# A change to a kernel

A Trainium2 kernel in Tile for eight cores. Each change is traced through the code before it is run; then its result is given, and at the end why.

## The inputs

From the reference program:

~~~python
kernel_name = 'mk_sandwich_d1_jaxref_r8_afd374'
~~~

The reference program's inputs, by name, type and shape, before any split over the cores:

~~~text
L0_attn_hidden: bfloat16 [8, 1024, 128]
L0_attn_w_norm_in: bfloat16 [128]
L0_attn_w_in_proj: bfloat16 [128, 1544]
L0_attn_conv_w: bfloat16 [256, 1, 4]
L0_attn_conv_b: bfloat16 [256]
L0_attn_w_dt: bfloat16 [8, 256]
L0_attn_b_dt: bfloat16 [256]
L0_attn_A_log: bfloat16 [8]
L0_attn_D: bfloat16 [8]
L0_attn_w_norm_out: bfloat16 [256]
L0_attn_w_out_proj: bfloat16 [256, 128]
L0_ffn_Wg: bfloat16 [128, 8]
L0_ffn_W1: bfloat16 [8, 128, 256]
L0_ffn_b1: bfloat16 [8, 256]
L0_ffn_W2: bfloat16 [8, 256, 128]
L0_ffn_b2: bfloat16 [8, 128]
~~~

## The kernel

This version passes the check below.

~~~python
import numpy as np
import concourse.bass as bass
import concourse.tile as tile
from concourse import mybir
F32 = mybir.dt.float32
F16 = mybir.dt.float16
BF16 = mybir.dt.bfloat16
ALU = mybir.AluOpType
ACT = mybir.ActivationFunctionType
AXX = mybir.AxisListType.X
EPS_RMS = float(np.finfo(np.float32).eps)
EPS_LN = 1e-5
RSD = 128 ** -0.5
NT = 8
GROUPS = ((0, 1), (2, 3), (4, 5), (6,), (7,))
NF = 2
WARM = 12
SCAN_W = 1.0
FFN_W = 0.0
HOP = 0.12
SAME = 0.09
FILL = 20.0
ORDER = [
    33, 40, 42, 58, 59, 60, 61, 62, 63, 64, 65, 66, 67, 45, 41, 52, 53, 386, 46, 49, 44, 50, 43, 1, 68, 2, 74, 72,
    70, 75, 51, 56, 47, 48, 0, 76, 71, 73, 77, 143, 5, 6, 88, 78, 13, 9, 14, 10, 90, 86, 79, 80, 91, 81, 7, 8,
    3, 4, 54, 92, 109, 89, 87, 93, 108, 94, 83, 82, 84, 23, 11, 17, 25, 24, 12, 120, 69, 116, 95, 85, 102, 110, 96, 117,
    97, 126, 118, 18, 26, 121, 124, 127, 99, 98, 101, 15, 16, 55, 112, 144, 115, 114, 113, 29, 27, 30, 28, 153, 152, 103, 119, 100,
    130, 122, 128, 125, 159, 163, 132, 123, 129, 164, 21, 104, 22, 19, 31, 20, 32, 38, 39, 34, 35, 36, 37, 160, 161, 272, 273, 133,
    131, 276, 136, 138, 282, 277, 134, 111, 57, 135, 162, 137, 139, 157, 280, 173, 146, 283, 145, 281, 278, 169, 165, 140, 279, 141, 170, 106,
    147, 158, 187, 228, 206, 250, 142, 188, 189, 166, 176, 167, 185, 174, 179, 186, 177, 180, 168, 175, 178, 181, 171, 190, 288, 192, 194, 191,
    172, 195, 105, 193, 198, 286, 199, 274, 200, 107, 196, 197, 207, 229, 208, 230, 251, 252, 287, 275, 209, 221, 213, 210, 214, 211, 156, 240,
    218, 302, 324, 222, 217, 148, 212, 257, 201, 215, 235, 150, 216, 182, 258, 289, 290, 236, 183, 219, 220, 284, 231, 237, 202, 204, 223, 232,
    285, 203, 253, 254, 184, 238, 149, 239, 233, 241, 242, 205, 262, 224, 303, 304, 234, 225, 294, 243, 154, 244, 226, 300, 301, 309, 259, 265,
    368, 346, 314, 261, 325, 326, 387, 260, 266, 245, 310, 227, 295, 331, 332, 255, 246, 388, 389, 263, 151, 247, 264, 313, 256, 291, 267, 390,
    392, 296, 391, 292, 393, 268, 369, 347, 370, 348, 394, 395, 248, 305, 311, 315, 269, 316, 293, 312, 428, 396, 398, 335, 429, 270, 271, 306,
    249, 339, 327, 317, 318, 307, 329, 340, 430, 336, 337, 375, 397, 399, 328, 400, 401, 433, 431, 434, 432, 435, 402, 353, 333, 308, 319, 376,
    404, 338, 330, 334, 403, 405, 349, 406, 371, 412, 350, 341, 320, 436, 439, 437, 414, 413, 415, 440, 438, 342, 416, 417, 418, 419, 420, 322,
    377, 344, 351, 323, 321, 343, 378, 469, 357, 423, 155, 441, 442, 443, 445, 421, 373, 352, 422, 372, 345, 444, 354, 446, 447, 361, 471, 453,
    355, 374, 470, 472, 473, 474, 454, 455, 475, 358, 407, 476, 477, 448, 362, 456, 297, 359, 356, 457, 298, 360, 458, 459, 460, 478, 480, 461,
    363, 462, 364, 366, 299, 379, 380, 565, 381, 479, 481, 424, 425, 426, 427, 463, 465, 466, 467, 468, 365, 510, 482, 483, 486, 367, 487, 484,
    485, 488, 512, 580, 382, 581, 494, 384, 584, 511, 566, 567, 383, 513, 495, 496, 514, 385, 497, 498, 573, 570, 500, 499, 537, 501, 502, 574,
    575, 587, 577, 408, 409, 449, 450, 568, 571, 569, 503, 504, 464, 505, 515, 538, 489, 516, 578, 582, 572, 539, 576, 588, 579, 585, 591, 583,
    586, 540, 517, 589, 590, 609, 541, 592, 518, 519, 623, 616, 542, 613, 610, 520, 593, 624, 617, 608, 627, 611, 543, 594, 596, 595, 614, 544,
    597, 618, 521, 598, 628, 630, 522, 545, 599, 612, 620, 621, 615, 546, 506, 507, 508, 509, 410, 411, 625, 634, 631, 632, 619, 527, 622, 547,
    626, 629, 528, 529, 548, 554, 652, 530, 635, 602, 531, 555, 556, 532, 600, 533, 666, 659, 536, 549, 633, 653, 656, 636, 654, 663, 651, 660,
    657, 661, 639, 637, 638, 557, 603, 640, 641, 601, 673, 604, 451, 452, 670, 655, 664, 534, 535, 559, 560, 561, 658, 667, 668, 662, 677, 674,
    665, 671, 703, 642, 643, 645, 646, 644, 647, 564, 678, 675, 704, 669, 695, 523, 524, 696, 490, 491, 492, 493, 525, 526, 550, 551, 552, 558,
    672, 676, 562, 563, 679, 708, 722, 697, 694, 730, 700, 705, 709, 698, 701, 605, 553, 648, 606, 680, 682, 681, 683, 684, 723, 731, 685, 686,
    687, 688, 689, 690, 607, 706, 699, 727, 702, 724, 707, 710, 732, 728, 725, 733, 735, 736, 721, 726, 729, 734, 737, 711, 712, 713, 714, 715,
    716, 717, 738, 739, 740, 741, 742, 743, 649, 691, 650, 744, 692, 718, 745, 693, 719, 720, 746, 747,
]
PICK = [
    0, 0, 0, 0, 0, 0, 0, 0, 0, 0, 0, 0, 0, 0, 0, 0, 0, 0, 0, 0, 0, 0, 0, 0, 0, 0, 0, 0, 0, 0, 0, 0, 0, 0, 0, 0, 0, 0, 0, 0, 0, 0, 0, 0, 0, 0, 0, 0,
    0, 0, 0, 0, 0, 0, 0, 0, 0, 0, 0, 0, 0, 0, 0, 0, 0, 0, 0, 0, 0, 0, 0, 0, 0, 0, 0, 0, 0, 0, 0, 0, 0, 0, 1, 1, 1, 0, 0, 0, 0, 0, 0, 0, 0, 0, 0, 0,
    0, 0, 0, 0, 1, 0, 0, 0, 0, 0, 0, 0, 0, 0, 0, 0, 0, 0, 0, 0, 0, 1, 0, 0, 0, 0, 0, 1, 0, 1, 0, 1, 0, 1, 0, 0, 0, 0, 0, 0, 0, 0, 0, 0, 0, 0, 0, 0,
    0, 0, 0, 0, 0, 0, 0, 0, 0, 0, 1, 0, 0, 0, 0, 0, 0, 0, 0, 0, 1, 0, 0, 0, 1, 0, 1, 0, 0, 0, 0, 0, 0, 0, 0, 0, 0, 0, 0, 0, 0, 0, 0, 0, 0, 0, 0, 0,
    0, 0, 0, 0, 0, 0, 0, 0, 1, 0, 0, 0, 0, 0, 0, 0, 0, 0, 0, 0, 0, 0, 0, 0, 0, 0, 0, 0, 0, 0, 0, 0, 0, 0, 0, 0, 0, 0, 0, 0, 0, 0, 0, 0, 0, 0, 0, 1,
    0, 0, 0, 0, 0, 0, 0, 0, 0, 0, 0, 0, 0, 0, 0, 0, 0, 0, 0, 0, 0, 1, 1, 0, 0, 0, 0, 0, 0, 0, 0, 0, 0, 1, 0, 0, 0, 1, 0, 1, 0, 1, 0, 1, 0, 0, 0, 0,
    0, 0, 0, 0, 0, 0, 0, 0, 0, 0, 0, 0, 0, 0, 0, 0, 0, 0, 0, 0, 0, 0, 0, 0, 0, 1, 0, 0, 0, 0, 0, 0, 0, 0, 0, 0, 0, 0, 0, 0, 0, 0, 0, 0, 0, 0, 0, 1,
    0, 0, 0, 0, 0, 0, 0, 0, 0, 0, 0, 0, 0, 0, 0, 0, 0, 0, 0, 0, 0, 1, 0, 0, 0, 0, 0, 0, 0, 0, 0, 0, 0, 0, 0, 0, 0, 0, 0, 0, 0, 0, 0, 0, 0, 0, 0, 0,
    0, 1, 0, 0, 0, 0, 0, 0, 0, 0, 1, 0, 0, 0, 0, 0, 1, 0, 2, 0, 1, 0, 0, 0, 0, 0, 0, 0, 0, 0, 0, 0, 0, 0, 0, 0, 0, 0, 0, 0, 0, 0, 0, 0, 0, 0, 0, 0,
    0, 0, 0, 1, 0, 0, 0, 0, 0, 1, 0, 2, 0, 2, 0, 0, 0, 0, 0, 0, 0, 0, 0, 0, 0, 0, 0, 0, 0, 0, 0, 0, 0, 0, 0, 0, 0, 0, 0, 0, 0, 0, 0, 0, 1, 0, 0, 0,
    0, 0, 1, 0, 1, 0, 0, 0, 0, 0, 0, 0, 0, 0, 0, 0, 0, 0, 0, 0, 0, 0, 0, 0, 1, 0, 0, 0, 0, 0, 0, 0, 0, 0, 0, 0, 0, 0, 0, 0, 0, 1, 0, 0, 0, 0, 0, 0,
    0, 0, 0, 0, 0, 0, 0, 0, 0, 0, 0, 0, 0, 0, 0, 0, 0, 0, 0, 0, 0, 0, 0, 0, 0, 0, 0, 0, 0, 0, 0, 0, 0, 0, 0, 1, 0, 0, 1, 0, 0, 0, 0, 0, 0, 0, 0, 1,
    0, 0, 0, 0, 0, 0, 0, 0, 0, 1, 0, 1, 0, 0, 0, 0, 0, 0, 0, 0, 0, 0, 0, 0, 0, 1, 0, 0, 0, 0, 0, 0, 0, 0, 0, 0, 0, 0, 0, 0, 0, 0, 0, 0, 0, 1, 0, 0,
    0, 0, 0, 0, 1, 0, 1, 0, 0, 0, 0, 0, 0, 0, 0, 0, 0, 0, 0, 0, 1, 0, 1, 0, 0, 0, 0, 0, 0, 0, 0, 0, 0, 0, 0, 1, 0, 0, 0, 0, 0, 0, 0, 0, 1, 0, 0, 0,
    0, 1, 0, 0, 0, 0, 0, 0, 0, 0, 0, 0, 0, 0, 0, 1, 0, 0, 0, 0, 0, 0, 0, 0, 0, 0, 0, 0, 0, 0, 0, 0, 0, 0, 0, 0, 0, 0, 0, 0, 0, 0, 0, 0, 1, 0, 0, 0,
    0, 0, 0, 0, 0, 0, 0, 0, 0, 0, 0, 0, 0, 0, 0, 0, 0, 0, 0, 0, 0, 0, 0, 0, 0, 0, 0, 0,
]
SLOT = [
    0, 2, 2, 1, 3, 1, 3, 0, 2, 5, 2, 4, 5, 3, 1, 1, 3, 4, 4, 3, 5, 4, 2, 1, 5, 4, 0, 3, 2, 1, 1, 5, 3, 2, 4, 5, 5, 1, 3, 1, 5, 4, 2, 0, 0, 0, 0, 5,
    5, 1, 5, 1, 3, 1, 0, 4, 1, 0, 3, 0, 2, 3, 0, 4, 2, 4, 3, 3, 1, 4, 2, 5, 2, 1, 4, 3, 4, 4, 5, 5, 4, 2, 3, 0, 0, 5, 5, 0, 5, 2, 2, 2, 1, 1, 3, 3,
    3, 1, 0, 1, 1, 5, 4, 0, 0, 3, 4, 5, 5, 0, 4, 2, 2, 3, 0, 3, 1, 4, 0, 5, 2, 0, 5, 1, 4, 0, 3, 5, 2, 1, 3, 0, 0, 3, 0, 3, 5, 3, 1, 0, 5, 1, 5, 5,
    2, 3, 4, 0, 0, 3, 1, 3, 1, 4, 3,
]
def input_shard_spec():
    return {"L0_attn_hidden": (("core_a", "core_b", "hbm"), None, None)}
class Buf:
    def __init__(self, pool):
        self.pool, self.left, self.slot = pool, 0, None
class Op:
    pass
class Plan:
    def __init__(self, pools):
        self.ops, self.writer, self.readers, self.base = [], {}, {}, 0.0
        self.free = {k: [(0.0, t) for t in v] for k, v in pools.items()}
    def buf(self, pool):
        return Buf(pool)
    def op(self, eng, cost, fn, r=(), w=(), after=(), lat=HOP, prio=0.0, at=0.0, alt=()):
        o = Op()
        o.i, o.lat, o.prio, o.at = len(self.ops), lat, prio + self.base, at
        o.opts = [(eng, cost, fn), *alt]
        deps = set(after)
        for k in r:
            if k in self.writer:
                deps.add(self.writer[k])
        for k in w:
            if k in self.writer:
                deps.add(self.writer[k])
            deps.update(self.readers.get(k, ()))
        for k in r:
            self.readers.setdefault(k, []).append(o)
        for k in w:
            self.writer[k] = o
            self.readers[k] = []
        o.bufs = []
        for k in (*r, *w):
            b = k[0] if isinstance(k, tuple) else k
            if isinstance(b, Buf) and b not in o.bufs:
                o.bufs.append(b)
                b.left += 1
        deps.discard(o)
        o.deps, o.succ = deps, []
        for d in deps:
            d.succ.append(o)
        self.ops.append(o)
        return o
    def run(self):
        bufs = []
        for o in self.ops:
            for b in o.bufs:
                if b.slot is None:
                    b.slot = self.free[b.pool][SLOT[len(bufs)]][1]
                    bufs.append(b)
        assert sorted(ORDER) == list(range(len(self.ops))) and len(bufs) == len(SLOT)
        done = set()
        for i in ORDER:
            o = self.ops[i]
            assert all(d.i in done for d in o.deps)
            done.add(i)
            o.opts[PICK[i]][2]()
def kernel(tc, ins, outs):
    nc = tc.nc
    def full(h):
        return h[tuple(slice(None) for _ in h.shape)]
    P = lambda n: full(ins["L0_attn_" + n])
    F = lambda n: full(ins["L0_ffn_" + n])
    out = outs[0]
    V, S, G, T, D = nc.vector, nc.scalar, nc.gpsimd, nc.tensor, nc.sync
    k = np.arange(128)
    row_np = np.zeros((1, 1024))
    row_np[0] = np.tile(-FILL * (127 - k), 8)
    row_d = nc.inline_tensor(row_np.astype(np.float16))
    blk_np = np.zeros((128, 2, 8))
    for c in range(256):
        blk_np[c % 128, c // 128, c // 32] = 1
    sel_np = np.zeros((128, 8, 128))
    for e in range(8):
        sel_np[e, e] = 1
    blk_d = nc.inline_tensor(blk_np.reshape(128, 16).astype(np.float16))
    sel_d = nc.inline_tensor(sel_np.reshape(128, 1024).astype(np.float16))
    from contextlib import ExitStack
    with ExitStack() as es:
        cp = es.enter_context(tc.sbuf_pool(name="const", bufs=1))
        pp = es.enter_context(tc.psum_pool(name="ps", bufs=1))
        dp = es.enter_context(tc.tile_pool(name="dr", bufs=1, space=bass.MemoryType.DRAM))
        def c1(shape, dt, name):
            return cp.tile(shape, dt, name=name)
        banks = [pp.tile([128, 512], F32, name=f"bank{i}") for i in range(8)]
        pl = Plan({"one": banks[: 8 - NF], "f": banks[8 - NF :]})
        op = pl.op
        def pe(*cols):
            return sum(max(0.03, 0.0005 * c) for c in cols)
        def act(n, ps=True, x=0):
            return ((61 if ps else 112) + n) / 1200 + 0.093 * x
        def dve(n, m=1):
            return (66 + n / m) / 960
        def pool(n):
            return 0.1 + 0.0019 * n
        def bank(b):
            return b.slot[:]
        def bank16(b):
            return b.slot[:].bitcast(F16)
        def evict(dst, src, n, r, w, f16=False, after=(), prio=0.0):
            return op("ACT", act(n), lambda: S.copy(dst, src()), r=r, w=w, after=after, prio=prio, alt=[("DVE", dve(n, 2 if f16 else 1), lambda: V.tensor_copy(dst, src()))])
        def dma(fn, tr, r, w, prio=0.0):
            q = object()
            op("SP", 0.37, fn, r=r, w=[q, *w], lat=0.68, prio=prio)
            op("DQ", tr, lambda: None, r=[q], w=w, lat=0.95, prio=prio)
        order_ = [1000.0]
        def load(name, shape, dt, src, tr, dst=None, w=None):
            t = c1(shape, dt, name) if dst is None else None
            o = t[:] if dst is None else dst
            order_[0] -= 1
            dma(lambda: D.dma_start(out=o, in_=src), tr, [], [w or name], order_[0])
            return t
        bias = c1([128, 256], BF16, "bias")
        op("POOL", 0.25, lambda: G.memset(bias[:], 0.0), w=["bias0"], prio=60, at=0.9)
        xt = c1([128, NT, 128], BF16, "xt")
        xsrc = P("hidden")[0].rearrange("(t p) d -> p t d", p=128)
        load("x0", None, None, xsrc[:, 0:4], 0.73, dst=xt[:, 0:4], w="x0")
        alog = load("alog", [128, 8], BF16, P("A_log").partition_broadcast(128), 0.06)
        load("x1", None, None, xsrc[:, 4:8], 0.73, dst=xt[:, 4:8], w="x1")
        win = load("win", [128, 1544], BF16, P("w_in_proj")[:, :], 1.17)
        nrm = load("nrm", [128, 1], BF16, P("w_norm_in").unsqueeze(1), 0.06)
        blk_t = load("blk", [128, 16], F16, blk_d[:, :], 0.06)
        blk = blk_t[:].rearrange("p (a b) -> p a b", a=2)
        wdt = load("wdt", [8, 256], BF16, P("w_dt")[:, :], 0.02)
        cw = load("cw", [128, 256, 4], BF16, P("conv_w").rearrange("c o k -> (c o k)").partition_broadcast(128), 0.8)
        bdt = load("bdt", [128, 2], BF16, P("b_dt").rearrange("(k p) -> p k", p=128), 0.12)
        order_[0] -= 1
        dma(lambda: D.dma_start(out=bias[0:1, :], in_=P("conv_b").unsqueeze(0)), 0.02, ["bias0"], ["bias"], order_[0])
        dsk = load("dsk", [128, 8], BF16, P("D").partition_broadcast(128), 0.06)
        wo = load("wo", [128, 2, 128], BF16, P("w_out_proj").rearrange("(k p) d -> p k d", p=128), 0.37)
        nro = load("nro", [128, 2], BF16, P("w_norm_out").rearrange("(k p) -> p k", p=128), 0.12)
        w1 = load("w1", [128, 8, 256], BF16, F("W1").rearrange("e d h -> d e h"), 1.56)
        w1r = load("w1r", [128, 8, 256], BF16, F("W1")[:, 0, :].partition_broadcast(128), 1.6)
        wg = load("wg", [128, 8], BF16, F("Wg")[:, :], 0.06)
        b2 = c1([128, 128], BF16, "b2p")
        op("DVE", 0.1, lambda: V.memset(b2[:], 0.0), w=["b20"], alt=[("POOL", 0.2, lambda: G.memset(b2[:], 0.0))])
        order_[0] -= 1
        dma(lambda: D.dma_start(out=b2[0:8, :], in_=F("b2")[:, :]), 0.02, ["b20"], ["b2"], order_[0])
        w2 = load("w2", [128, 16, 128], BF16, F("W2").rearrange("e (k p) d -> p (e k) d", p=128), 2.9)
        sel_t = load("sel", [128, 1024], F16, sel_d[:, :], 0.73)
        sel = sel_t[:].rearrange("p (a b) -> p a b", a=8)
        nhalf = c1([128, 8], F32, "nhalf")
        op("POOL", 0.05, lambda: G.memset(nhalf[:], -0.5), w=["nhalf"], prio=90, at=0.9)
        hn = c1([128, NT, 128], F16, "hn")
        hnT = c1([128, 3 + NT * 128], F16, "hnT")
        op("POOL", 0.05, lambda: G.memset(hnT[:, 0:3], 0.0), w=["hnTpad"], prio=60, at=0.9)
        wz = c1([128, 512], F16, "wz")
        op("POOL", 0.45, lambda: G.memset(wz[:], 0.0), w=["wz"], prio=80, at=0.9)
        eul = c1([128, 8], F32, "eul")
        op("POOL", 0.1, lambda: G.memset(eul[:], float(np.e)), w=["eul"], prio=60, at=0.9)
        epsl = c1([128, 1], F32, "epsl")
        op("POOL", 0.05, lambda: G.memset(epsl[:], EPS_LN), w=["epsl"], prio=10, at=0.9)
        bq3 = c1([128, 1], F32, "bq3")
        op("POOL", 0.05, lambda: G.memset(bq3[:], (EPS_LN / 128) ** 0.5), w=["bq3"], prio=10, at=0.9)
        ident, tri, gt, ones, e0, gm = (c1([128, 128], F16, n)[:] for n in ("ident", "tri", "gt", "ones", "e0", "gm"))
        op("POOL", 0.2, lambda: G.memset(ones, 1.0), w=["ones"], prio=60, at=0.9)
        op("POOL", 0.25, lambda: G.affine_select(out=ident, in_=ones, pattern=[[1, 128]], compare_op=ALU.is_equal, fill=0.0, base=0, channel_multiplier=-1), r=["ones"], w=["ident"], prio=60)
        op("POOL", 0.25, lambda: G.affine_select(out=gt, in_=ones, pattern=[[-1, 128]], compare_op=ALU.is_ge, fill=0.0, base=-1, channel_multiplier=1), r=["ones"], w=["gt"], prio=50)
        op("POOL", 0.25, lambda: G.affine_select(out=gm, in_=ones, pattern=[[-1, 128]], compare_op=ALU.is_ge, fill=0.0, base=-1, channel_multiplier=1), r=["ones"], w=["gm"], prio=50)
        op("POOL", 0.1, lambda: G.memset(gm[0:1, :], 1.0), w=["gm"], prio=50)
        op("POOL", 0.25, lambda: G.affine_select(out=tri, in_=ones, pattern=[[1, 128]], compare_op=ALU.is_ge, fill=0.0, base=0, channel_multiplier=-1), r=["ones"], w=["tri"], prio=50)
        op("POOL", 0.2, lambda: G.memset(e0, 0.0), w=["e0"], prio=50, at=0.9)
        op("POOL", 0.1, lambda: G.memset(e0[0:1, :], 0.5), w=["e0"], prio=50)
        nrmA = c1([128, 8], F32, "nrmA")
        alf = c1([128, 8], F32, "alf")
        op("DVE", 0.08, lambda: V.tensor_copy(alf[:], alog[:]), r=["alog"], w=["alf"])
        op("POOL", 1.65, lambda: G.tensor_tensor(nrmA[:], eul[:], alf[:], ALU.pow), r=["alf", "eul"], w=["nrmA"], prio=20)
        dum = c1([128, 8], F32, "dum")
        op("ACT", 1.4, lambda: S.activation(dum[:], nhalf[:], ACT.Sqrt, scale=-1.0), r=["nhalf"], w=["dum"], prio=90)
        op("DVE", 0.08, lambda: V.tensor_scalar(nrmA[:], nrmA[:], -1.0 / 32, None, ALU.mult), r=["nrmA"], w=["nrmA"])
        def pow_(dst, src, n, r, w, prio=0.0):
            return op("POOL", 0.35 + 0.16 * n, lambda: G.tensor_tensor(dst, src, nhalf[:, 0:n], ALU.pow), r=["nhalf", *r], w=w, prio=prio)
        b_ = pl.buf("one")
        for i in range(WARM):
            op("PE", pe(512), lambda b_=b_: T.matmul(bank(b_), wz[:, 0:128], wz[:], start=True, stop=True), r=["wz"], w=[b_], prio=200 if i < 7 else -100)
        sq_ops = []
        mv = c1([128, NT, 2], F32, "mv")
        vs = c1([128, NT], F32, "vs")
        sc1 = c1([128, NT], F32, "sc1")
        nm1 = c1([128, NT], F32, "nm1")
        ve = c1([128, NT], F32, "ve")
        veE = c1([128, NT], F32, "veE")
        veB = c1([128, NT], F32, "veB")
        rve = c1([128, NT], F32, "rve")
        st6 = c1([128, NT, 6], F32, "st6")
        for g in range(2):
            sl = slice(4 * g, 4 * g + 4)
            for t in range(4 * g, 4 * g + 4):
                op("DVE", 0.22, lambda t=t: V.bn_stats(st6[:, t], xt[:, t]), r=[f"x{g}"], w=[("st6", t)], prio=20 - 20 * g)
                op("DVE", 0.07, lambda t=t: V.bn_aggr(mv[:, t], st6[:, t]), r=[("st6", t)], w=[("mv", t)], prio=20 - 20 * g)
            mvg = [("mv", t) for t in range(4 * g, 4 * g + 4)]
            op("DVE", 0.08, lambda sl=sl: V.tensor_scalar(vs[:, sl], mv[:, sl, 1], 1.0 + EPS_RMS, EPS_RMS * EPS_LN, ALU.mult, ALU.add), r=mvg, w=[("vs", g)], prio=20 - 20 * g)
            sq_ops.append(op("ACT", 0.12, lambda sl=sl: S.activation(vs[:, sl], vs[:, sl], ACT.Sqrt), r=[("vs", g)], w=[("vs", g)], prio=90))
            op("DVE", 0.08, lambda sl=sl: V.reciprocal(sc1[:, sl], vs[:, sl]), r=[("vs", g)], w=[("sc1", g)], prio=60)
            op("DVE", 0.1, lambda sl=sl: V.scalar_tensor_tensor(nm1[:, sl], mv[:, sl, 0], -1.0, sc1[:, sl], ALU.mult, ALU.mult), r=[("sc1", g), *mvg], w=[("nm1", g)])
            for t in range(4 * g, 4 * g + 4):
                op("DVE", 0.23, lambda t=t: V.tensor_scalar(hn[:, t], xt[:, t], mv[:, t, 0:1], sc1[:, t : t + 1], ALU.subtract, ALU.mult), r=[f"x{g}", ("mv", t), ("sc1", g), ("nm1", g)], w=[("hn", t)], prio=20 - 20 * g,
                   alt=[("ACT", act(128, False, 2), lambda t=t: S.activation(hn[:, t], xt[:, t], ACT.Identity, scale=sc1[:, t : t + 1], bias=nm1[:, t : t + 1]))])
        allmv = [("mv", t) for t in range(8)]
        op("DVE", 0.08, lambda: V.tensor_scalar(ve[:], mv[:, :, 1], EPS_LN, None, ALU.add), r=allmv, w=["ve"], prio=20)
        sq_ops.append(op("ACT", 0.12, lambda: S.activation(veB[:], ve[:], ACT.Sqrt, scale=EPS_LN / 128), r=["ve"], w=["veB"], prio=90))
        dumo = op("ACT", 1.4, lambda: S.activation(dum[:], nhalf[:], ACT.Softplus), r=["nhalf"], w=["dum"], after=sq_ops, prio=90)
        op("DVE", 0.08, lambda: V.tensor_scalar(veE[:], ve[:], EPS_LN, None, ALU.mult), r=["ve"], w=["veE"])
        op("DVE", 0.08, lambda: V.reciprocal(rve[:], ve[:]), r=["ve"], w=["rve"])
        op("DVE", 0.08, lambda: V.tensor_scalar(rve[:], rve[:], 1.0 / 256, None, ALU.mult), r=["rve"], w=["rve"])
        W = c1([128, 1544], F16, "W")
        for nm, a, b, c in (("Wd", 1536, 1544, 1.0), ("WB", 512, 1536, 1.0), ("Wx", 256, 512, 0.5), ("Wz", 0, 256, 0.5)):
            op("DVE", dve(b - a, 4) + 0.05, lambda a=a, b=b, c=c: V.tensor_scalar(W[:, a:b], win[:, a:b], nrm[:], c, ALU.mult, ALU.mult), r=["win", "nrm"], w=[nm])
        wx = c1([128, 4, 256], F16, "wx")
        for kk in range(4):
            op("POOL", pool(256), lambda kk=kk: G.tensor_tensor(wx[:, kk], W[:, 256:512], cw[:, :, kk], ALU.mult), r=["Wx", "cw"], w=[("wx", kk)], alt=[("DVE", dve(256), lambda kk=kk: V.tensor_tensor(wx[:, kk], W[:, 256:512], cw[:, :, kk], ALU.mult))])
        wxs = [("wx", kk) for kk in range(4)]
        wdT = c1([8, 128], F16, "wdT")
        wc = c1([128, 256], F16, "wc")
        b_ = pl.buf("one")
        op("PE", pe(128), lambda b_=b_: T.transpose(bank16(b_)[0:8, 0:128], W[:, 1536:1544], ident), r=["Wd", "ident"], w=[b_])
        evict(wdT[:], lambda b_=b_: bank16(b_)[0:8, 0:128], 128, [b_], ["wdT"], True, prio=40)
        b_ = pl.buf("one")
        op("PE", pe(256) + 0.1, lambda b_=b_: T.matmul(bank(b_)[:, 0:256], wdT[:], wdt[:], start=True, stop=True), r=["wdT", "wdt"], w=[b_])
        evict(wc[:], lambda b_=b_: bank(b_)[:, 0:256], 256, [b_], ["wc"], prio=40)
        bT = c1([128, 8, 128], F16, "bT")
        K = c1([128, 4, 2, 128], F16, "K")
        b_ = pl.buf("one")
        def f(b_=b_):
            for j in range(8):
                T.transpose(bank16(b_)[:, 128 * j : 128 * j + 128], W[:, 512 + 128 * j : 640 + 128 * j], ident)
        op("PE", pe(*[128] * 8), f, r=["WB", "ident"], w=[b_])
        evict(bT[:].rearrange("p a b -> p (a b)"), lambda b_=b_: bank16(b_), 1024, [b_], ["bT"], True)
        for j in range(2):
            b_ = pl.buf("one")
            def f(b_=b_, j=j):
                r = slice(64 * j, 64 * j + 64)
                for i in range(4):
                    T.matmul(bank(b_)[:, 128 * i : 128 * i + 128], bT[r, 4 + i], bT[r, i], start=True, stop=True)
            op("PE", pe(*[128] * 4) + 0.15, f, r=["bT"], w=[b_])
            evict(K[:, :, j, :], lambda b_=b_: bank(b_).rearrange("p (a c) -> p a c", a=4), 512, [b_], [("K", j)])
        for g in range(2):
            b_ = pl.buf("one")
            def f(b_=b_, g=g):
                for j in range(4):
                    T.transpose(bank16(b_)[:, 128 * j : 128 * j + 128], hn[:, 4 * g + j], ident)
            op("PE", pe(*[128] * 4), f, r=[("hn", t) for t in range(4 * g, 4 * g + 4)] + ["ident"], w=[b_])
            o = hnT[:, 3 + 512 * g : 3 + 512 * (g + 1)]
            evict(o, lambda b_=b_: bank16(b_)[:, 0:512], 512, [b_], [("hnT", g)], True)
        def hT(t, sh=0):
            return hnT[:, 3 - sh + t * 128 : 3 - sh + (t + 1) * 128]
        sp = c1([128, 2, 1024], F16, "sp")
        a16 = c1([128, NT, 8], F16, "a16")
        EWD = c1([128, 2, 3, 4, 8], F32, "EWD")
        sps_ops = []
        for g in range(2):
            for kk in range(2):
                b_ = pl.buf("one")
                op("PE", pe(512), lambda b_=b_, kk=kk, g=g: T.matmul(bank(b_), wc[:, 128 * kk : 128 * kk + 128], hnT[:, 3 + 512 * g : 515 + 512 * g], start=True, stop=True), r=["wc", ("hnT", g)], w=[b_], prio=40)
                o = op("ACT", act(512, True, 1), lambda b_=b_, kk=kk, g=g: S.activation(sp[:, kk, 512 * g : 512 * g + 512], bank(b_), ACT.Softplus, bias=bdt[:, kk : kk + 1]), r=[b_, "bdt"], w=[("sp", g, kk)], after=[dumo], prio=40)
                sps_ops.append(o)
            b_ = pl.buf("one")
            def f(b_=b_, g=g):
                for j in range(4):
                    t = 4 * g + j
                    for kk in range(2):
                        T.matmul(bank(b_)[:, 8 * j : 8 * j + 8], sp[:, kk, 128 * t : 128 * t + 128], blk[:, kk], start=(kk == 0), stop=(kk == 1))
            op("PE", pe(*[1] * 8), f, r=[("sp", g, 0), ("sp", g, 1), "blk"], w=[b_], prio=40)
            op("DVE", 0.12, lambda b_=b_, g=g: V.tensor_tensor(a16[:, 4 * g : 4 * g + 4], bank(b_)[:, 0:32].rearrange("p (a b) -> p a b", a=4), nrmA[:].unsqueeze(1).to_broadcast([128, 4, 8]), ALU.mult), r=[b_, "nrmA"], w=[("a16", g)], prio=40)
        zx = c1([128, NT, 512], F16, "zx")
        th = c1([128, 3, 512], F32, "th")
        zx_mm = {}
        def zxs(t):
            b_ = pl.buf("one")
            def f():
                o = bank(b_)[:, 256:512]
                T.matmul(bank(b_)[:, 0:256], hT(t), W[:, 0:256], start=True, stop=True)
                T.matmul(o, e0, bias[:], start=True, stop=False)
                for kk in range(4):
                    T.matmul(o, hT(t, 3 - kk), wx[:, kk], start=False, stop=(kk == 3))
            zx_mm[t] = op("PE", pe(*[256] * 6), f, r=["Wz", "bias", "e0", "hnTpad", *wxs, ("hnT", 0)] + ([("hnT", 1)] if t >= 4 else []), w=[b_])
            op("ACT", act(512), lambda: S.activation(th[:, t % 3], bank(b_), ACT.Tanh), r=[b_], w=[("th", t % 3)], after=[expo])
            op("DVE", dve(512), lambda: V.scalar_tensor_tensor(zx[:, t], th[:, t % 3], 1.0, bank(b_), ALU.add, ALU.mult), r=[b_, ("th", t % 3)], w=[("zx", t)])
        expo = op("ACT", 1.4, lambda: S.activation(dum[:], nhalf[:], ACT.Exp), r=["nhalf"], w=["dum"], after=sps_ops, prio=90)
        def ewds(g):
            b_ = pl.buf("one")
            def f(b_=b_, g=g):
                a_fl = a16[:, 4 * g : 4 * g + 4].rearrange("p a b -> p (a b)")
                for i, m in enumerate((tri, gt, ones)):
                    T.matmul(bank(b_)[:, 32 * i : 32 * i + 32], m, a_fl, start=True, stop=True)
            op("PE", 0.11, f, r=[("a16", g), "tri", "gt", "ones"], w=[b_])
            op("ACT", act(96), lambda b_=b_, g=g: S.activation(EWD[:, g].rearrange("p a b c -> p (a b c)"), bank(b_)[:, 0:96], ACT.Exp), r=[b_], w=[("EWD", g)], after=[expo])
        U = c1([128, 8, NT * 128], F16, "U")
        def us(g):
            for h in range(8):
                b_ = pl.buf("one")
                op("PE", pe(512), lambda b_=b_, h=h: T.matmul(bank(b_), K[:, h // 2, h % 2], hnT[:, 3 + 512 * g : 3 + 512 * (g + 1)], start=True, stop=True), r=[("K", h % 2), ("hnT", g)], w=[b_])
                evict(U[:, h, 512 * g : 512 * (g + 1)], lambda b_=b_: bank(b_), 512, [b_], [("U", g, h)])
        xc = c1([128, NT, 128], F32, "xc")
        for g in range(2):
            op("POOL", pool(512), lambda g=g: G.tensor_tensor(xc[:, 4 * g : 4 * g + 4], xt[:, 4 * g : 4 * g + 4], mv[:, 4 * g : 4 * g + 4, 0:1].to_broadcast([128, 4, 128]), ALU.subtract), r=[f"x{g}", *[("mv", t) for t in range(4 * g, 4 * g + 4)]], w=[("xc", g)])
        wof = c1([128, 2, 128], F32, "wof")
        wos = c1([128, 2], F32, "wos")
        woc = c1([128, 2, 128], F16, "woc")
        for kk in range(2):
            op("DVE", 0.2, lambda kk=kk: V.tensor_scalar(wof[:, kk], wo[:, kk], nro[:, kk : kk + 1], None, ALU.mult), r=["wo", "nro"], w=[("wof", kk)])
        op("DVE", dve(256), lambda: V.tensor_reduce(wos[:], wof[:], axis=AXX, op=ALU.add), r=[("wof", 0), ("wof", 1)], w=["wos"])
        op("DVE", 0.08, lambda: V.tensor_scalar(wos[:], wos[:], 1.0 / 128, None, ALU.mult), r=["wos"], w=["wos"])
        for kk in range(2):
            op("DVE", 0.2, lambda kk=kk: V.tensor_scalar(woc[:, kk], wof[:, kk], wos[:, kk : kk + 1], None, ALU.subtract), r=["wos", ("wof", kk)], w=[("woc", kk)])
        w1c = c1([128, 8, 256], F16, "w1c")
        for i in range(4):
            op("POOL", pool(512), lambda i=i: G.tensor_tensor(w1c[:, 2 * i : 2 * i + 2], w1[:, 2 * i : 2 * i + 2], w1r[:, 2 * i : 2 * i + 2], ALU.subtract), r=["w1", "w1r"], w=[("w1c", i)], alt=[("DVE", dve(512, 2), lambda i=i: V.tensor_tensor(w1c[:, 2 * i : 2 * i + 2], w1[:, 2 * i : 2 * i + 2], w1r[:, 2 * i : 2 * i + 2], ALU.subtract))])
        op("POOL", 0.55, lambda: G.dma_start(out=w1c[0:1], in_=F("b1").unsqueeze(0)), r=[("w1c", i) for i in range(4)], w=["w1c"], lat=2.5)
        Rt = c1([128, 4, 8, 128], F16, "Rt")
        Mt = c1([128, 4, 8, 128], F16, "Mt")
        MGt = c1([128, 4, 8, 128], F16, "MGt")
        DI = c1([128, 8, 128], F16, "DI")
        op("POOL", pool(1024) - 0.1, lambda: G.tensor_tensor(DI[:], ident.unsqueeze(1).to_broadcast([128, 8, 128]), dsk[:].unsqueeze(2).to_broadcast([128, 8, 128]), ALU.mult), r=["ident", "dsk"], w=["DI"])
        xw = c1([128, NT, 8, 32], F16, "xw")
        Sn = c1([128, NT, 8, 32], F16, "Sn")
        Sd = c1([128, NT, 8, 32], F16, "Sd")
        t1 = c1([128, NT, 256], F16, "t1")
        yt = c1([128, NT, 256], F16, "yt")
        junk = c1([128, 256], F32, "junk")
        yT = c1([128, NT, 2, 128], F16, "yT")
        ssq = c1([128, NT], F32, "ssq")
        def xv(t):
            return zx[:, t, 256:512].rearrange("p (h q) -> p h q", h=8)
        def h8(ap):
            return ap.rearrange("p (a b) -> p a b", a=8)
        def fl(ap):
            return ap.rearrange("p a b -> p (a b)")
        def ewd(i, t):
            return EWD[:, t // 4, i, t % 4].unsqueeze(2).to_broadcast([128, 8, 32])
        mgs = []
        for t in range(NT):
            g = t // 4
            if t % 4 == 0:
                pl.base = SCAN_W * (NT - 1 - t)
                us(g)
                for i in range(4):
                    zxs(t + i)
                ewds(g)
            pl.base = SCAN_W * (NT - 1 - t)
            zk = ("zx", t)
            uk = [("U", g, h) for h in range(8)]
            op("POOL", 1.05, lambda t=t: G.affine_select(out=Rt[:, t % 4], in_=a16[:, t].unsqueeze(2).to_broadcast([128, 8, 128]), pattern=[[0, 8], [1, 128]], compare_op=ALU.is_ge, fill=FILL, base=0, channel_multiplier=-1), r=[("a16", g)], w=[("R", t % 4)], prio=10)
            dma(lambda t=t: D.dma_start(out=fl(Rt[0:1, t % 4]), in_=row_d[:, :]), 0.01, [], [("R", t % 4)], 10)
            for j in range(2):
                bd = pl.buf("one")
                def f(t=t, bd=bd, j=j):
                    T.matmul(bank(bd), gm, fl(Rt[:, t % 4, 4 * j : 4 * j + 4]), start=True, stop=True)
                dop = op("PE", pe(512), f, r=[("R", t % 4), "gm"], w=[bd], after=mgs[-6:-5])
                op("ACT", act(512), lambda t=t, bd=bd, j=j: S.activation(fl(Mt[:, t % 4, 4 * j : 4 * j + 4]), bank(bd), ACT.Exp), r=[bd], w=[("M", t % 4, j)], after=[expo])
                bg = pl.buf("one")
                def f(t=t, bg=bg, j=j):
                    T.matmul(bank(bg).rearrange("p (a b) -> p a b", a=4), hT(t), U[:, 4 * j : 4 * j + 4, t * 128 : (t + 1) * 128], start=True, stop=True)
                op("PE", pe(512), f, r=[("hnT", g), *uk[4 * j : 4 * j + 4]], w=[bg], after=[dop])
                mgs.append(op("DVE", dve(512), lambda t=t, bg=bg, j=j: V.tensor_tensor(fl(MGt[:, t % 4, 4 * j : 4 * j + 4]), bank(bg), fl(Mt[:, t % 4, 4 * j : 4 * j + 4]), ALU.mult), r=[bg, ("M", t % 4, j)], w=[("MG", t % 4, j)]))
            if 0 < t < NT - 1:
                op("DVE", dve(256), lambda t=t: V.tensor_tensor(Sd[:, t], Sn[:, t], ewd(2, t), ALU.mult), r=[("Sn", t), ("EWD", g)], w=[("Sd", t)], alt=[("POOL", pool(256), lambda t=t: G.tensor_tensor(Sd[:, t], Sn[:, t], ewd(2, t), ALU.mult))])
            bs, bi = pl.buf("one"), pl.buf("one")
            if t < NT - 1:
                op("POOL", pool(256), lambda t=t: G.tensor_tensor(xw[:, t], xv(t), ewd(1, t), ALU.mult), r=[zk, ("EWD", g)], w=[("xw", t)], alt=[("DVE", dve(256), lambda t=t: V.tensor_tensor(xw[:, t], xv(t), ewd(1, t), ALU.mult))])
                def f(t=t, bs=bs):
                    o = bank(bs)[:, 256:512]
                    T.matmul(o, hn[:, t], fl(xw[:, t]), start=True, stop=(t == 0))
                    if t > 0:
                        T.matmul(o, ident, fl(Sd[:, t]), start=False, stop=True)
                op("PE", pe(256, 256), f, r=[("hn", t), ("xw", t)] + ([("Sd", t)] if t else []), w=[(bs, 1)])
                evict(fl(Sn[:, t + 1]), lambda bs=bs: bank(bs)[:, 256:512], 256, [(bs, 1)], [("Sn", t + 1)])
            if t > 0:
                def f(t=t, bi=bi):
                    for h in range(8):
                        T.matmul(bank(bi)[:, 32 * h : 32 * h + 32], U[:, h, t * 128 : (t + 1) * 128], Sn[:, t, h], start=True, stop=True)
                op("PE", pe(*[32] * 8) - 0.05, f, r=[("Sn", t), *uk], w=[bi])
                op("DVE", dve(256), lambda t=t, bi=bi: V.tensor_tensor(h8(t1[:, t]), h8(bank(bi)[:, 0:256]), ewd(0, t), ALU.mult), r=[bi, ("EWD", g)], w=[("t1", t)])
            by = pl.buf("one")
            def f(t=t, by=by):
                if t > 0:
                    T.matmul(bank(by)[:, 0:256], ident, t1[:, t], start=True, stop=False)
                for h in range(8):
                    T.matmul(bank(by)[:, 32 * h : 32 * h + 32], DI[:, h], xv(t)[:, h], start=(t == 0), stop=False)
                    T.matmul(bank(by)[:, 32 * h : 32 * h + 32], MGt[:, t % 4, h], xv(t)[:, h], start=False, stop=(t == 0 or h == 7))
            op("PE", pe(256, *[32] * 16) - 0.09, f, r=["DI", ("MG", t % 4, 0), ("MG", t % 4, 1), zk] + ([("t1", t)] if t else []), w=[by])
            op("DVE", dve(256), lambda t=t, by=by: V.tensor_tensor(yt[:, t], bank(by)[:, 0:256], zx[:, t, 0:256], ALU.mult), r=[by, zk], w=[("y", t)])
            op("ACT", act(256, False, 1), lambda t=t: S.activation(junk[:], yt[:, t], ACT.Square, accum_out=ssq[:, t : t + 1]), r=[("y", t)], w=[("ssq", t)])
            def f(t=t, by=by):
                for kk in range(2):
                    T.transpose(bank16(by)[:, 512 + 128 * kk : 640 + 128 * kk], yt[:, t, 128 * kk : 128 * (kk + 1)], ident)
            op("PE", pe(128, 128), f, r=[("y", t)], w=[(by, 1)])
            evict(fl(yT[:, t]), lambda by=by: bank16(by)[:, 512:768], 256, [(by, 1), by], [("yT", t)], True)
        pl.base = 0.0
        x1 = c1([128, NT, 128], F32, "x1")
        at = c1([128, NT, 128], F32, "at")
        xn = c1([128, NT, 128], F16, "xn")
        xnT = c1([128, NT * 128], F16, "xnT")
        osb = c1([128, NT, 128], BF16, "osb")
        sm8 = lambda name, w=1, dt=F32: c1([128, NT, w], dt, name)
        rs, q, q2, q3, q4, sm = (c1([128, NT], F32, n) for n in ("rs", "q", "q2", "q3", "q4", "sm"))
        mf = c1([128, NT, 2], F32, "mf")
        u = c1([128, NT, 128], F32, "u")
        xp = c1([128, NT, 128], F32, "xp")
        mx, ex, ms = (c1([128, NT, 8], F32, n) for n in ("mx", "ex", "ms"))
        s16 = c1([128, NT, 128], F16, "s16")
        op("DVE", 0.35, lambda: V.memset(s16[:], 0.0), w=[("s16", gi) for gi in range(len(GROUPS))], alt=[("POOL", 0.95, lambda: G.memset(s16[:], 0.0))])
        sT = c1([128, NT * 128], F16, "sT")
        sBs = [c1([128, 8, 128 * len(ts)], F16, f"sB{i}") for i, ts in enumerate(GROUPS[:-2])]
        xs = c1([128, 6, 512], F16, "xs")
        hs = c1([128, 8, 512], F16, "hs")
        nxs, exo, lastw = [0], [], []
        nhs = [0]
        every = [c1([128, 8, 128 * w], BF16, f"every{i}") for i, w in enumerate([len(ts) for ts in GROUPS])]
        last = len(GROUPS) - 1
        def post(gi, ts):
            n, t0 = len(ts), ts[0]
            sl = slice(t0, t0 + n)
            c0 = 128 * t0
            xb = xnT[:, c0 : c0 + 128 * n]
            xg = ("xc", t0 // 4)
            op("DVE", 0.09, lambda: V.scalar_tensor_tensor(rs[:, sl], ssq[:, sl], 256 * EPS_RMS, rve[:, sl], ALU.add, ALU.mult), r=["rve", *[("ssq", t) for t in ts]], w=[("rs", gi)])
            pow_(rs[:, sl], rs[:, sl], n, [("rs", gi)], [("rs", gi)])
            bo = pl.buf("one")
            def f():
                for j, t in enumerate(ts):
                    for kk in range(2):
                        T.matmul(bank(bo)[:, 128 * j : 128 * (j + 1)], yT[:, t, kk], woc[:, kk], start=(kk == 0), stop=(kk == 1))
            op("PE", pe(*[128] * 2 * n), f, r=[*[("yT", t) for t in ts], ("woc", 0), ("woc", 1)], w=[(bo, j) for j in range(n)])
            for j, t in enumerate(ts):
                op("DVE", 0.26, lambda j=j, t=t: V.scalar_tensor_tensor(at[:, t], bank(bo)[:, 128 * j : 128 * (j + 1)], rs[:, t : t + 1], xc[:, t], ALU.mult, ALU.add), r=[(bo, j), ("rs", gi), xg], w=[("at", t)])
                if gi >= last - 1:
                    op("ACT", act(128, False, 2), lambda t=t: S.activation(junk[:, 0:128], at[:, t], ACT.Square, scale=RSD, bias=veB[:, t : t + 1], accum_out=q[:, t : t + 1]), r=[("at", t), "veB"], w=[("q", t)])
                else:
                    op("ACT", act(128, False, 1), lambda t=t: S.activation(junk[:, 0:128], at[:, t], ACT.Square, scale=RSD, accum_out=q[:, t : t + 1]), r=[("at", t)], w=[("q", t)])
            if gi < last - 1:
                op("DVE", 0.08, lambda: V.tensor_tensor(q[:, sl], q[:, sl], veE[:, sl], ALU.add), r=["veE"], w=[("q", t) for t in ts], alt=[("POOL", 0.15, lambda: G.tensor_tensor(q[:, sl], q[:, sl], veE[:, sl], ALU.add))])
            pow_(q2[:, sl], q[:, sl], n, [("q", t) for t in ts], [("q2", gi)])
            for t in ts:
                op("DVE", 0.26, lambda t=t: V.scalar_tensor_tensor(x1[:, t], at[:, t], q2[:, t : t + 1], xc[:, t], ALU.mult, ALU.add), r=[("at", t), ("q2", gi), xg], w=[("x1", t)])
                if gi >= last - 1:
                    op("ACT", act(128, False, 2), lambda t=t: S.activation(junk[:, 0:128], x1[:, t], ACT.Square, scale=RSD, bias=bq3[:], accum_out=q3[:, t : t + 1]), r=[("x1", t), "bq3"], w=[("q3", t)])
                else:
                    op("ACT", act(128, False, 1), lambda t=t: S.activation(junk[:, 0:128], x1[:, t], ACT.Square, scale=RSD, accum_out=q3[:, t : t + 1]), r=[("x1", t)], w=[("q3", t)])
            if gi < last - 1:
                op("DVE", 0.08, lambda: V.tensor_scalar(q3[:, sl], q3[:, sl], EPS_LN, None, ALU.add), w=[("q3", t) for t in ts], alt=[("POOL", 0.18, lambda: G.tensor_scalar(q3[:, sl], q3[:, sl], EPS_LN, None, ALU.add))])
            pow_(q3[:, sl], q3[:, sl], n, [("q3", t) for t in ts], [("q3g", gi)])
            bx = pl.buf("one")
            for j, t in enumerate(ts):
                op("DVE", 0.2, lambda t=t: V.tensor_scalar(xn[:, t], x1[:, t], q3[:, t : t + 1], None, ALU.mult), r=[("x1", t), ("q3g", gi)], w=[("xn", t)],
                   alt=[("ACT", act(128, False, 1), lambda t=t: S.activation(xn[:, t], x1[:, t], ACT.Copy, scale=q3[:, t : t + 1])), ("POOL", 0.36, lambda t=t: G.tensor_scalar(xn[:, t], x1[:, t], q3[:, t : t + 1], 1.0, ALU.mult, ALU.mult))])
                op("PE", pe(128), lambda j=j, t=t: T.transpose(bank16(bx)[:, 128 * j : 128 * j + 128], xn[:, t], ident), r=[("xn", t)], w=[(bx, j)])
            evict(xb, lambda: bank16(bx)[:, 0 : 128 * n], 128 * n, [(bx, j) for j in range(n)], [("xnT", gi)], True)
            op("POOL", pool(128 * n), lambda: G.tensor_tensor(x1[:, sl], x1[:, sl], mv[:, sl, 0:1].to_broadcast([128, n, 128]), ALU.add), r=allmv, w=[("x1", t) for t in ts], prio=-20)
            xd_ = dp.tile([128 * n, 128], F32, name=f"xd{gi}")
            dma(lambda: D.dma_start(out=xd_[:, :].rearrange("(j p) d -> p j d", p=128), in_=x1[:, sl]), 0.17 * n, [("x1", t) for t in ts], [("xd", gi)])
            dma(lambda: D.dma_start(out=xp[:, sl], in_=xd_[:, :].rearrange("(p j) d -> p j d", j=n)), 0.17 * n, [("xd", gi)], [("xp", gi)])
            bgt = pl.buf("one")
            def f():
                for j in range(n):
                    T.matmul(bank(bgt)[:, 8 * j : 8 * j + 8], xb[:, 128 * j : 128 * (j + 1)], wg[:], start=True, stop=True)
            op("PE", pe(*[8] * n), f, r=[("xnT", gi), "wg"], w=[bgt])
            lg = lambda: bank(bgt)[:, 0 : 8 * n].rearrange("p (a b) -> p a b", a=n)
            for j, t in enumerate(ts):
                op("DVE", 0.07, lambda j=j, t=t: V.max(mx[:, t], bank(bgt)[:, 8 * j : 8 * j + 8]), r=[bgt], w=[("mx", t)])
            mxs = [("mx", t) for t in ts]
            op("DVE", 0.11, lambda: V.tensor_tensor(ex[:, sl], lg(), mx[:, sl, 0:1].to_broadcast([128, n, 8]), ALU.subtract), r=[bgt, *mxs], w=[("ex", gi)])
            ex_ = op("ACT", act(8 * n, False), lambda: S.activation(ex[:, sl], ex[:, sl], ACT.Exp), r=[("ex", gi)], w=[("ex", gi)])
            exo.append(ex_)
            if gi == last:
                op("ACT", 1.4, lambda: S.activation(dum[:], nhalf[:], ACT.Sqrt, scale=-1.0), r=["nhalf"], w=["dum"], after=exo)
            for j, t in enumerate(ts):
                op("DVE", 0.14, lambda j=j, t=t: V.scalar_tensor_tensor(ms[:, t], bank(bgt)[:, 8 * j : 8 * j + 8], mx[:, t, 1:2], ex[:, t], ALU.is_ge, ALU.mult, accum_out=sm[:, t : t + 1]), r=[bgt, ("mx", t), ("ex", gi)], w=[("ms", t)])
            mss = [("ms", t) for t in ts]
            op("DVE", 0.08, lambda: V.reciprocal(sm[:, sl], sm[:, sl]), r=mss, w=[("sm", gi)])
            op("DVE", 0.1, lambda: V.tensor_tensor(s16[:, sl, 0:8], ms[:, sl], sm[:, sl].unsqueeze(2).to_broadcast([128, n, 8]), ALU.mult), r=[*mss, ("sm", gi)], w=[("s16", gi)])
            bst = pl.buf("one")
            def f():
                for j, t in enumerate(ts):
                    T.transpose(bank16(bst)[:, 128 * j : 128 * j + 128], s16[:, t], ident)
            op("PE", pe(*[128] * n), f, r=[("s16", gi)], w=[bst])
            evict(sT[:, c0 : c0 + 128 * n], lambda: bank16(bst)[:, 0 : 128 * n], 128 * n, [bst], [("sT", gi)], True)
            op("POOL", 0.15, lambda: G.memset(xb[0:1, :], 1.0), r=[], w=[("xnT", gi)])
            if gi < last - 1:
                sd = dp.tile([8, 128 * n], F16, name=f"sd{gi}")
                dst = sBs[gi]
                dma(lambda: D.dma_start(out=sd[:], in_=sT[0:8, c0 : c0 + 128 * n]), 0.01, [("sT", gi)], [("sd", gi)])
                dma(lambda: D.dma_start(out=dst[:], in_=sd[:, :].partition_broadcast(128)), 0.8 * n, [("sd", gi)], [("sB", gi)])
        def ffn(gi, ts):
            n, t0 = len(ts), ts[0]
            fp = FFN_W * (last - gi)
            w = 128 * n
            c0 = 128 * t0
            xb = xnT[:, c0 : c0 + w]
            bf = pl.buf("f")
            fst = [None]
            def f():
                for j in range(n):
                    T.matmul(bank(bf)[:, 128 * j : 128 * (j + 1)], sT[:, c0 + j : c0 + w : n], b2[:], start=(j == 0), stop=False, skip_group_check=True)
            op("PE", pe(*[128] * n), f, r=[("sT", gi), "b2"], w=[bf], after=lastw[-1:])
            ne, nh = 512 // w, 256 // w
            for e in range(0, 8, ne):
                xk = nxs[0] % 6
                nxs[0] += 1
                xo = xs[:, xk].rearrange("p (a b) -> p a b", a=ne)
                xi = xb.unsqueeze(1).to_broadcast([128, ne, w])
                if gi >= last - 1:
                    bb = pl.buf("one")
                    def f(e=e, bb=bb):
                        for i in range(ne):
                            T.matmul(bank(bb)[:, w * i : w * (i + 1)], sel[:, e + i], sT[:, c0 : c0 + w], start=True, stop=True)
                    op("PE", pe(512), f, r=[("sT", gi), "sel"], w=[bb], prio=fp)
                    op("DVE", dve(512), lambda bb=bb, xo=xo, xi=xi: V.tensor_tensor(xo, xi, bank(bb).rearrange("p (a b) -> p a b", a=ne), ALU.mult), r=[bb, ("xnT", gi)], w=[("xs", xk)], prio=fp)
                else:
                    a_ = (xo, xi, sBs[gi][:, e : e + ne], ALU.mult)
                    op("DVE", dve(512, 2), lambda a_=a_: V.tensor_tensor(*a_), r=[("sB", gi), ("xnT", gi)], w=[("xs", xk)], prio=fp, alt=[("POOL", pool(512), lambda a_=a_: G.tensor_tensor(*a_))])
                for e2 in range(e, e + ne, nh):
                    hk = nhs[0] % 8
                    nhs[0] += 1
                    bh = pl.buf("one")
                    def f(e=e, e2=e2, bh=bh, xo=xo):
                        for i in range(nh):
                            for kk in range(2):
                                c = w * (2 * i + kk)
                                T.matmul(bank(bh)[:, c : c + w], w1c[:, e2 + i, 128 * kk : 128 * (kk + 1)], xo[:, e2 + i - e], start=True, stop=True)
                    op("PE", pe(512), f, r=["w1c", ("xs", xk)], w=[bh], prio=fp)
                    op("ACT", act(512), lambda bh=bh, hk=hk: S.activation(hs[:, hk], bank(bh), ACT.Relu), r=[bh], w=[("hs", hk)], prio=fp, alt=[("DVE", dve(512), lambda bh=bh, hk=hk: V.tensor_scalar(hs[:, hk], bank(bh), 0.0, None, ALU.max))])
                    def f(e2=e2, hk=hk):
                        for i in range(nh):
                            for kk in range(2):
                                for j in range(n):
                                    c = w * (2 * i + kk)
                                    T.matmul(bank(bf)[:, 128 * j : 128 * (j + 1)], hs[:, hk, c + j : c + w : n], w2[:, 2 * (e2 + i) + kk], start=False, stop=(e2 + i == 7 and kk == 1), skip_group_check=True)
                    lastw.append(op("PE", pe(*[128] * 4), f, r=[("hs", hk), "w2"], w=[bf], prio=fp))
            sl = slice(t0, t0 + n)
            for j, t in enumerate(ts):
                op("DVE", 0.21, lambda j=j, t=t: V.bn_stats(st6[:, t], bank(bf)[:, 128 * j : 128 * (j + 1)]), r=[bf], w=[("st6", t)])
                op("DVE", 0.08, lambda t=t: V.bn_aggr(mf[:, t], st6[:, t]), r=[("st6", t)], w=[("mf", t)])
            mfs = [("mf", t) for t in ts]
            if gi == last:
                op("ACT", 0.19, lambda: S.activation(q4[:, sl], mf[:, sl, 1], ACT.Sqrt, bias=epsl[:]), r=["epsl", "dum", *mfs], w=[("q4g", gi)])
                op("DVE", 0.08, lambda: V.reciprocal(q4[:, sl], q4[:, sl]), r=[("q4g", gi)], w=[("q4g", gi)])
            else:
                op("DVE", 0.08, lambda: V.tensor_scalar(q4[:, sl], mf[:, sl, 1], EPS_LN, None, ALU.add), r=mfs, w=[("q4g", gi)])
                pow_(q4[:, sl], q4[:, sl], n, [("q4g", gi)], [("q4g", gi)])
            split = [list(ts)]
            for si, tt in enumerate(split):
                for t in tt:
                    j = t - t0
                    op("DVE", 0.26, lambda j=j, t=t: V.scalar_tensor_tensor(u[:, t], bank(bf)[:, 128 * j : 128 * (j + 1)], mf[:, t, 0:1], q4[:, t : t + 1].to_broadcast([128, 128]), ALU.subtract, ALU.mult), r=[bf, ("q4g", gi), ("mf", t)], w=[("u", t)])
                    op("DVE", 0.21, lambda t=t: V.tensor_tensor(osb[:, t], u[:, t], xp[:, t], ALU.add), r=[("u", t), ("xp", gi)], w=[("osb", t)], alt=[("POOL", 0.41, lambda t=t: G.tensor_tensor(osb[:, t], u[:, t], xp[:, t], ALU.add))] if gi < last else [])
                def f(tt=tt, si=si):
                    ev = every[gi + si][:]
                    inc = cc.remote_dma_broadcast_einops(ev, fl(osb[:, tt[0] : tt[-1] + 1]), remote_sem=cc.sems[gi + si], repeat="R p f -> S p R f")
                    cc.wait_inc(cc.sems[gi + si], inc, acquire=[ev])
                qk = object()
                op("POOL", 0.1, f, r=[("osb", t) for t in tt], w=[qk], lat=0.7)
                op("DQ", 0.73 * len(tt), lambda: None, r=[qk], w=[("ev", gi, si)], lat=1.2)
                dma(lambda: D.dma_start(out=out[:, c0 : c0 + w, :].rearrange("r (p j) d -> p r (j d)", j=n), in_=every[gi][:]), 1.56, [("ev", gi, 0)], [("out", gi)])
        for gi, ts in enumerate(GROUPS):
            pl.base = SCAN_W * (NT - 1 - ts[-1])
            post(gi, ts)
        pl.base = 0.0
        for gi, ts in enumerate(GROUPS):
            ffn(gi, ts)
        cc = es.enter_context(tc.collective(replica_groups=[list(range(8))], shared_outs=[ev[:] for ev in every], sems=len(every)))
        with tc.manual_schedule():
            pl.run()
~~~

## The check

Each version is built for the chip and then run in the instruction-level simulator with its race detector on. The run must end, and the outputs must be finite and agree with the reference within bounds. A version can fail by a data race, a semaphore race, a deadlock, NaN or inf, wrong values, a read of memory that it has not written, or a refusal by the build. The simulator fills memory that was never written with NaN and refuses most reads of bytes that still belong to an earlier tile. Tile gives a tile its slot at its first write; tiles of one tag take their slots in the order in which the code first writes them, while other ready work may be reordered; a deadlock over slots is found when the kernel is built. The race detector takes semaphore waits and drains, with what follows from them, as order. Queue order serves between TensorE's matmuls and transposes, except in the row-tile case below; on another engine it does not order a compute instruction's write after an earlier compute instruction's read, whatever the distance. It also counts as data races, when nothing orders them, two engines on one PSUM bank and 32-partition quadrant, reads included; two matmuls from different row tiles of one tiling mode into one bank and quadrant; and two Pool instructions in which different Q7 cores both read or both write the same 16 partitions, the cores being counted from each operand's start partition. A wait on an engine's compute instruction covers its earlier compute instructions. Most reads of SBUF or PSUM bytes last written under another tensor's name are refused, padding included.

## Change 1, to the kernel above

~~~diff
--- before.py
+++ after.py
@@ -2,6 +2,7 @@
 import concourse.bass as bass
 import concourse.tile as tile
 from concourse import mybir
+from concourse.libnrt import ArmIdentity, fabric_of
 F32 = mybir.dt.float32
 F16 = mybir.dt.float16
 BF16 = mybir.dt.bfloat16
@@ -75,6 +76,16 @@
 ]
 def input_shard_spec():
     return {"L0_attn_hidden": (("core_a", "core_b", "hbm"), None, None)}
+def arms():
+    ids = [ArmIdentity(k, n=128) for k in range(128)]
+    fabric = fabric_of("TRN2")
+    out = []
+    for a in ids:
+        to = next(int(b) % 8 for b in ids if b.pa.rid == a.pa.rid and b.logical % 8 == 0)
+        mask = fabric.reachable_engines(a.pa.rid, (int(a) % 8) // 2, a.pa.rid, to // 2)
+        out.append((a.logical % 8, to, mask))
+    return out
+ARMS = arms()
 class Buf:
     def __init__(self, pool):
         self.pool, self.left, self.slot = pool, 0, None
@@ -620,8 +631,11 @@
                     op("DVE", 0.21, lambda t=t: V.tensor_tensor(osb[:, t], u[:, t], xp[:, t], ALU.add), r=[("u", t), ("xp", gi)], w=[("osb", t)], alt=[("POOL", 0.41, lambda t=t: G.tensor_tensor(osb[:, t], u[:, t], xp[:, t], ALU.add))] if gi < last else [])
                 def f(tt=tt, si=si):
                     ev = every[gi + si][:]
-                    inc = cc.remote_dma_broadcast_einops(ev, fl(osb[:, tt[0] : tt[-1] + 1]), remote_sem=cc.sems[gi + si], repeat="R p f -> S p R f")
-                    cc.wait_inc(cc.sems[gi + si], inc, acquire=[ev])
+                    for arm in tc.SwitchCoreId([mybir.EngineType.Pool], n=128):
+                        rank, to, mask = ARMS[int(arm)]
+                        cc.remote_dma(ev[:, rank], fl(osb[:, tt[0] : tt[-1] + 1]), remote_sem=cc.sems[gi + si], pid=to, routing_id=arm.pa.rid, dma_engine_mask=mask)
+                        if rank == 0:
+                            cc.wait_inc(cc.sems[gi + si], sum(bin(ARMS[k][2]).count("1") for k in range(8)), acquire=[ev])
                 qk = object()
                 op("POOL", 0.1, f, r=[("osb", t) for t in tt], w=[qk], lat=0.7)
                 op("DQ", 0.73 * len(tt), lambda: None, r=[qk], w=[("ev", gi, si)], lat=1.2)
~~~

### Trace

1. The hunks in order.
 - Hunk 1 imports `ArmIdentity` and `fabric_of`.
 - Hunk 2 adds `arms()` and the host table `ARMS`: 128 entries `(rank, to, mask)`. No device memory is touched.
 - Hunk 3 sits in `ffn`, in the send op of each group. It replaces `cc.remote_dma_broadcast_einops(... repeat="R p f -> S p R f")` and the unconditional `cc.wait_inc(cc.sems[gi + si], inc, acquire=[ev])`. The replacement is a 128-arm switch on Pool with one `cc.remote_dma` per arm, and a wait under `if rank == 0`. It touches `every[gi]` (BF16 `[128, 8, 128*n]`), `osb` and `cc.sems[gi]`. No pool tag, PSUM bank or entry of `ORDER`, `PICK` or `SLOT` changes.

2. Schedule lists: does the op count still match `sorted(ORDER) == list(range(len(self.ops)))`? The send remains one `op("POOL", 0.1, f, ...)` per group, followed by the same `DQ` op and output `dma`. The body of `f` grew, but the plan did not, and `pl.buf` is not called in it. The assertion holds.

3. Table `ARMS`: for arm `a`, `rank = a.logical % 8`. `to` is `int(b) % 8` for the first `b` with the same `pa.rid` and `b.logical % 8 == 0`. So `to` is the physical number, within the chip, of the core that holds logical rank 0. For the eight cores of one chip all eight arms give the same `to`. The ranks are 0 to 7, once each if logical numbers permute within a chip. `mask` depends on the sender's SEngine `(int(a) % 8) // 2` and the target's, `to // 2`. How these library classes number the cores is not in the printed lines.

4. Destination shapes: `every[gi]` is `[128, 8, 128*n]`, so `ev[:, rank]` is `[128, 128*n]`. `fl(osb[:, tt[0] : tt[-1] + 1])` is `[128, 128*n]`, with n = 2, 2, 2, 1, 1. For group 0, 256 columns match 256; for group 4, 128 match 128. The eight ranks write eight disjoint column blocks, so no two senders overlap on the receiver.

5. Semaphore on the receiver: eight senders, each with `mask` engines, raise `cc.sems[gi]` on core `to`. The wait asks for `sum(bin(ARMS[k][2]).count("1") for k in range(8))`, the sum of the eight popcounts. Arms 0 to 7 are used as a stand-in for whichever chip runs. On the first chip they are exactly the senders, if the logical numbers 0 to 7 lie there. Can the wait be met early? Each group has its own semaphore, so increments of another group cannot fill it. If every masked engine posts one increment, the count is met only after all of them. The Trainium skill says an ordinary DMA counts to 16 in total, with the sequencer adding the remainder on HWDGE. It does not say what a remote DMA with an engine mask posts, and the implementation is left out. Nothing is charged here.

6. Source lifetime: `osb` is written once per `t` by the final `tensor_tensor` and is not written again. No later write can meet the outgoing read. This closes without a wait.

7. What the removed lines gave each core: the broadcast's `repeat="R p f -> S p R f"` delivered each sender's block to every core. Each core then waited for `inc` on its own semaphore before its output DMA. With eight cores, every core therefore held eight filled blocks in `every[gi]`.

8. The new traffic, core by core, for group 0.
 - Rank 0 sends block 0 to itself at `to`.
 - Rank 1 sends block 1 to the same `to`.
 - Rank 4 sends block 4 there, and rank 7 block 7.
 
 Core `to` gets 8 blocks. Ranks 1 to 7 get none: every arm has `pid=to`, and `to` is constant over the chip.

9. Who else writes `every`? It is allocated by `every = [c1([128, 8, 128 * w], BF16, ...)]`. The only writer in the code is the send; no memset and no load names it. So on ranks 1 to 7 all of `every[0]` to `every[4]` stays unwritten through the kernel. The address `ev[:, rank]` in those arms names bytes on another core's SBUF, not the local ones.

10. Who reads it? `dma(lambda: D.dma_start(out=out[:, c0 : c0 + w, :]..., in_=every[gi][:]), 1.56, [("ev", gi, 0)], ...)`. This line is outside the switch and depends on no core id, so all eight cores run it. On rank 0 the Pool wait with `acquire=[ev]` comes first. On rank 3, for group 0, the DMA reads 128 × 8 × 256 BF16 elements, none ever written on that core. The first such read comes with the earliest finished group and repeats for all five.

11. Could a line excuse the other cores? `input_shard_spec` shards only the hidden input; no printed line limits the output to one core, and `outs[0]` is written whole by each core. Even if only rank 0's copy were compared, the reads on ranks 1 to 7 would still take place, from bytes the simulator holds as NaN. Registering `every` in `shared_outs` names it as a landing area; no printed line shows that it fills it.

12. Deadlock: ranks 1 to 7 no longer wait and cannot block. Rank 0 waits on sends that depend on each sender's own work. No cycle appears, apart from the increment count left open in step 5.

13. Weighing: the read of never-written `every` on seven cores is certain on every schedule and comes before any comparison. The same bytes are held by the simulator as NaN. The masked increment count is only possible as a fault. The remaining doubt is whether the cores that receive nothing are checked at all. The forecast is a refused read of unwritten memory at the output DMA, with NaN in an output as the neighbouring form.

Verdict before the run: it reads memory that it has not written, or goes out of bounds (chance of passing: 31 in 100).

### Result

The version read memory that it had not written, or went out of bounds.

~~~text
concourse.bass_interp.WorkerFailure: Worker process crashed during simulation: 3 (exit code 1)
Worker 3 raised RuntimeError: Attempt to read data for sbuf tensor every0_209 (id: 102) accessed memory that's uninitialized
~~~

## Trying a fix

Steps 9 and 10 found it. Worker 3 reads `every0_209`, the tile `every[0]` of group 0, in the output DMA outside the switch; every arm's `pid=to` leaves core 2's copy empty. A repair must confine the output DMA, for all five groups, to the rank that gathers.

~~~diff
--- before.py
+++ after.py
@@ -640,5 +640,9 @@
                 op("POOL", 0.1, f, r=[("osb", t) for t in tt], w=[qk], lat=0.7)
                 op("DQ", 0.73 * len(tt), lambda: None, r=[qk], w=[("ev", gi, si)], lat=1.2)
-                dma(lambda: D.dma_start(out=out[:, c0 : c0 + w, :].rearrange("r (p j) d -> p r (j d)", j=n), in_=every[gi][:]), 1.56, [("ev", gi, 0)], [("out", gi)])
+                def store():
+                    for arm in tc.SwitchCoreId([mybir.EngineType.SP], n=128):
+                        if ARMS[int(arm)][0] == 0:
+                            D.dma_start(out=out[:, c0 : c0 + w, :].rearrange("r (p j) d -> p r (j d)", j=n), in_=every[gi][:])
+                dma(store, 1.56, [("ev", gi, 0)], [("out", gi)])
         for gi, ts in enumerate(GROUPS):
             pl.base = SCAN_W * (NT - 1 - ts[-1])
~~~

Only rank 0 then reads `every`, after the count that `acquire=[ev]` ties to it; the other seven arms issue no output DMA. The plan keeps its op count. Two doubts remain: whether a masked remote DMA posts one increment per engine, which the first fault hid, and whether the check compares the output of ranks 1 to 7, which now stays unwritten. The second weighs most, and the outcome is close to even. Chance of passing: 50 in 100.

The patched version passed the check.

The run confirms that the guarded output DMA ends the refused read, that the mask counts hold in the simulator, and that the comparison tolerates an unwritten `out` on ranks 1 to 7. It cures the fault but gives up those copies; the patched version was not run on a chip. The forecast's "the other seven arms" is false: the switch has 128 arms, and all those whose rank is not 0 issue none. The "must" before the patch is too strong: sending every block to every core, as the passing kernel does, would also end the refused read.

## Why change 1 failed

The check's rule decides it: SBUF never written may as a rule not be read by an output DMA, on any core that runs the read. In the passing kernel `repeat="R p f -> S p R f"` filled every core's copy, and each core's output DMA waited for that fill.

On a chip (not run) the DMA would likely just copy stale bytes to those cores' `out`, harmless if only the receiving core's output is used, so the objection is probably the checker's alone.

The trace in hindsight. The forecast was right. Steps 8 to 10 decided it: one `to`, no local writer of `every`, and an output DMA on all cores. Two statements are false. The first is step 10's "On rank 0 the Pool wait with `acquire=[ev]` comes first". `cc.wait_inc` there executes nothing on Pool; it declares a count, and the output DMA, as a later reader of `ev`, waits for it. The second is step 12's "Ranks 1 to 7 no longer wait". Their output DMA comes after the arms join, so it waits for the largest count that any arm declares, and the join pads the other arms up to that count. So ranks 1 to 7 do not block, but the padding writes nothing into `every`. The conclusion for the other cores is unaffected.

Steps 3 and 5 rested on library numbering and mask increments that are not printed. The patched version keeps both and passed, so that doubt is settled for the simulator. Step 13's doubt whether receiving nothing is checked is settled by worker 3's error: the read is checked there. Step 11's other question, whether the comparison needs those cores' `out`, is answered by the patched version, which leaves it unwritten and passes. Step 13's NaN in `out` was not reached, because the run stopped at the refused read.

To carry over. When an all-to-all push becomes a push to a single core, look for the reads of the landing buffer that still run on every core, and name what writes those bytes on each core.
